# A change to a kernel

A Trainium2 kernel in raw Bass. Each change is traced through the code before it is run; then its result is given, and at the end why.

## The inputs

From the reference program:

~~~python
kernel_name = 'mk_seq_preln_d2_jaxref_r4_53f6dd'
~~~

The reference program's inputs, by name, type and shape:

~~~text
L0_attn_x: float32 [4, 1024, 256]
L0_attn_ln_w: float32 [256]
L0_attn_ln_b: float32 [256]
L0_attn_Wi: float32 [64, 256]
L0_attn_bi: float32 [64]
L0_attn_Wf: float32 [64, 256]
L0_attn_bf: float32 [64]
L0_attn_Wz: float32 [64, 256]
L0_attn_bz: float32 [64]
L0_attn_Wo: float32 [64, 256]
L0_attn_bo: float32 [64]
L0_attn_Wp: float32 [256, 64]
L0_attn_bp: float32 [256]
L0_ffn_w12: float32 [8, 1024, 256]
L0_ffn_w3: float32 [8, 256, 512]
L0_ffn_gate_w: float32 [8, 256]
L1_attn_Q: float32 [64, 256, 16]
L1_attn_K: float32 [64, 256, 16]
L1_attn_V: float32 [64, 256, 16]
L1_attn_W: float32 [256, 64, 16]
L1_ffn_gate_w: bfloat16 [32, 256]
L1_ffn_bias: float32 [32]
L1_ffn_W1: bfloat16 [32, 256, 128]
L1_ffn_W3: bfloat16 [32, 256, 128]
L1_ffn_W2: bfloat16 [32, 128, 256]
L1_ffn_sw1: bfloat16 [128, 256]
L1_ffn_sw3: bfloat16 [128, 256]
L1_ffn_sw2: bfloat16 [256, 128]
~~~

## The kernel

This version passes the check below. Parts that the changes do not touch are left out, as marked.

~~~python
from contextlib import ExitStack
import concourse.bass as bass
from concourse import mybir
F32 = mybir.dt.float32
F32R = mybir.dt.float32r
BF16 = mybir.dt.bfloat16
I32 = mybir.dt.int32
U32 = mybir.dt.uint32
ALU = mybir.AluOpType
ACT = mybir.ActivationFunctionType
AX_X = mybir.AxisListType.X
P = 128
EPS = 1e-5
# ... lines 14 to 25 left out
    def done(self, ins):
        ins.then_inc(self.sem, 1)
        self.n += 1
    def sync(self):
        at = self.base + self.n
        self.eng.wait_ge(self.sem, at if self.i is None else self.i * self.per + at)
def network(nc, x_in, a_params, w12T, w3T, gate0T, wqkT, wvT, woT, swT, bias1, ewT, out):
    B, S, D = x_in.shape
    T = B * S
    NT = T // P
    KD = D // P
# ... lines 37 to 39 left out
    NH, DQ = wqkT.shape[2], wqkT.shape[3] // 2
    N = (a_params.shape[1] - 3 * D - 4 - 2 * KD) // (4 * KD)
# ... lines 42 to 44 left out
    G = 4
    GT = G * P
    NG = T // GT
# ... lines 48 to 53 left out
    QT = S // P
    NC2 = S // 512
    ATT_SCALE = (DQ / D) / DQ
    Z_SCALE = (DQ / D) ** 0.5 * (D / DQ) ** 0.5 / NH
    x_tiles = x_in.rearrange("b (i p) d -> p (b i) d", p=P)
# ... lines 59 to 65 left out
    xT_d = nc.dram_tensor("xT3", (NG, P, KD, GT), F32).ap()
# ... lines 67 to 69 left out
    with ExitStack() as ctx:
# ... lines 71 to 91 left out
        shifts = sb("shifts", [P, NT])
# ... lines 93 to 106 left out
        X = place("X", [P, NT, D])
# ... lines 108 to 112 left out
        PS = ctx.enter_context(nc.psum_tensor("PS", [P, 8, 512], F32))
# ... lines 114 to 119 left out
        a_xT = place("a_xT", [P, KD, 2 * S])
        a_rows = [place(f"a_rows{n}", [P, G, D]) for n in range(2)]
# ... lines 122 to 125 left out
        a_par = place("a_par", [P, a_params.shape[1]])
        a_wT = a_par[:, 0:KD * 4 * N].rearrange("p (k g n) -> p k g n", k=KD, g=4)
        a_wpT = [a_par[:, KD * 4 * N + b * D:KD * 4 * N + (b + 1) * D] for b in range(2)]
        a_bp = a_par[:, KD * 4 * N + 2 * D:KD * 4 * N + 3 * D]
        a_bias = a_par[:, KD * 4 * N + 3 * D:KD * 4 * N + 3 * D + 4]
        a_lnw = a_par[:, KD * 4 * N + 3 * D + 4:KD * 4 * N + 3 * D + 4 + KD]
        a_lnb = a_par[:, KD * 4 * N + 3 * D + 4 + KD:KD * 4 * N + 3 * D + 4 + 2 * KD]
        a_xstat = place("a_xstat", [P, 2 * QT, 6])
        a_xmv = place("a_xmv", [P, 2 * QT, 2])
        a_var = place("a_var", [P, 2 * QT])
        a_rstd = [place(f"a_rstd{n}", [P, 2 * QT]) for n in range(2)]
        a_shift = [place(f"a_shift{n}", [P, 2 * QT]) for n in range(2)]
        a_tmp = place("a_tmp", [P, 2 * QT])
# ... lines 139 to 166 left out
        b_xT = [place(f"b_xT{j}", [P, KD, GT]) for j in range(2)]
# ... lines 168 to 246 left out
        r_xT = place("r_xT", [P, KD, GT])
# ... lines 248 to 268 left out
        d_sth = [place(f"d_sth{j}", [I1, GT]) for j in range(2)]
        d_sh = [place(f"d_sh{j}", [I1, GT]) for j in range(2)]
# ... lines 271 to 285 left out
        d_xT = [place(f"d_xT{g}", [P, KD, GT]) for g in range(NG)]
# ... lines 287 to 292 left out
        s_x = [sem(f"x_loaded{g}") for g in range(NG)]
# ... lines 294 to 298 left out
        s_aw = sem("a_weights_loaded")
        s_we = sem("small_weights_ready")
        s_axn = sem("a_xn_ready")
        s_atp = sem("a_xn_transposed")
        s_axT = sem("a_xT_ready")
        s_agate = sem("a_gate_ready")
        s_agev = sem("a_gate_taken")
        s_stat = sem("statistics_ready")
        s_abp = sem("a_bias_added")
# ... lines 308 to 416 left out
        def tile_of(t, n):
            return X[:, bass.ds(t + n, 1), :].rearrange("p a d -> p (a d)")
        RSQRT_STEPS = 11
        def rsqrt(dve, st, var, rstd, tmp):
            st.done(dve.tensor_scalar(tmp[:, :].bitcast(I32), var[:, :].bitcast(I32), 1, None, ALU.logical_shift_right))
            st.sync()
            st.done(dve.tensor_scalar(rstd[:, :].bitcast(I32), tmp[:, :].bitcast(I32), -1.0, float(0x5F3759DF),
                                      ALU.mult, ALU.add))
            for _ in range(3):
                st.sync()
                st.done(dve.tensor_tensor(tmp[:, :], rstd[:, :], rstd[:, :], ALU.mult))
                st.sync()
                st.done(dve.scalar_tensor_tensor(tmp[:, :], tmp[:, :], -0.5, var[:, :], ALU.mult, ALU.mult))
                st.sync()
                st.done(dve.scalar_tensor_tensor(rstd[:, :], tmp[:, :], 1.5, rstd[:, :], ALU.add, ALU.mult))
            st.sync()
# ... lines 433 to 441 left out
        def all_rstds(dve, st, t=0, n=NT):
            v = variances[:, bass.ds(t, n)]
            st.done(dve.tensor_scalar(v, v, 1.0, EPS, ALU.mult, ALU.add))
            st.sync()
            rsqrt(dve, st, v, rstds[:, bass.ds(t, n)], rstds_tmp[:, bass.ds(t, n)])
        def apply_norm(dve, t, rows, xn_ready):
            for q in range(G):
                dve.tensor_scalar(rows[:, q, :], tile_of(t, q), means[:, bass.ds(t + q, 1)], rstds[:, bass.ds(t + q, 1)],
                                  ALU.subtract, ALU.mult).then_inc(xn_ready, 1)
        def transpose_group(pe, bank, rows):
            for k in range(KD):
                for q in range(G):
                    ins = pe.transpose(PS[:, bank + k, q * P:(q + 1) * P], rows[:, q, k * P:(k + 1) * P], ident[:, :])
            return ins
# ... lines 456 to 482 left out
        FIRST_ORDER = [[f"X{k}" for k in range(KD * S // GT)]
                       + [f"M{n}" for n in range(len(CHUNKS))] + ["T"] + [f"N{n}" for n in range(4)]]
        def places(orders):
# ... lines 486 to 496 left out
        def batch_turns(b, route, nxt):
            before = list(places(FIRST_ORDER)[1])
            if route:
                for r in range(2):
                    before[r] += places(batch_order(False, True))[1][r] - places(batch_order(True, True))[1][r]
            each = places(batch_order(route, True))[1]
            assert places(FIRST_ORDER)[2] == 0 and places(batch_order(route, True))[2] == 0
            return [{name: (r, b * each[r] + (before[r] + 1 + n)) for name, (r, n) in table.items()}
                    for table in places(batch_order(route, nxt))[0]]
        def splits(b, hd=0):
            return isinstance(b, int) and b == 0 and hd < NH
        def v_split(a):
            return 2 * a + 1
        def qk_split(head):
            return head + 3 if head else 2
        def first_turns():
            return {name: (r, n + 1) for name, (r, n) in places(FIRST_ORDER)[0][0].items()}
        FIRST_V_BANK = 6
        SHARED_BANK = (3, 0)
        EARLY = 3
        def shared_bank(g):
            return SHARED_BANK[g % 2] if g < EARLY else 6
# ... lines 519 to 531 stand in the diff
                sp.dma_start(acc0[g * GT:(g + 1) * GT, :].rearrange("(q p) d -> p q d", p=P), X[:, g * G:(g + 1) * G, :]).then_inc(s_xs, 16)
            for e in range(E0):
                for k in range(KD):
                    sp.dma_start(b_w12T[:, k, e * 2 * H0:(e + 1) * 2 * H0], w12T[:, k, e * 2 * H0:(e + 1) * 2 * H0]).then_inc(s_bw, 16)
            sp.wait_ge(s_const, 2)
            sp.sem_inc(s_pass, 1)
            with sp.Fori(0, E1) as r:
                sp.dma_start(routed1[bass.ds(r * C1, C1), :].rearrange("(a p) d -> p a d", p=P), b_empty[:, :, :]).then_inc(s_dz, 16)
            for g in range(GP):
                store_x1(g)
            sp.wait_ge(s_ah, 2)
            for k in range(KH):
                sp.dma_start(b_w3T[:, k, :], w3T[:, k, :]).then_inc(s_bw3, 16)
# ... lines 545 to 549 left out
            for g in range(GP, NG):
# ... lines 551 to 569 left out
            def load_x(g):
                sp.dma_start(X[:, g * G:(g + 1) * G, :], acc0[g * GT:(g + 1) * GT, :].rearrange("(q p) d -> p q d", p=P)).then_inc(s_x[g], 16)
# ... lines 572 to 655 left out
            for b in range(1, B):
                batch_operands(b, True, b < B - 1)
            for h in range(2):
                sp.wait_ge(s_cw[h], NPAIR * 16 + (B - 1) * NPAIR * 32)
# ... lines 660 to 682 left out
            for j, (rows, loaded) in enumerate(((d_acc, s_x), (d_acc1, s_sum))):
                sp.wait_ge(s_dyst[j], 32 * (E1 // 2))
                for g in range(NG):
                    sp.dma_start(rows[:, g * G:(g + 1) * G, :],
                                 acc[j][g * GT:(g + 1) * GT, :].rearrange("(q p) d -> p q d", p=P)).then_inc(loaded[g], 16)
            sp.wait_ge(s_out, 16 * NG)
        @block.gpsimd
        def _(pool):
# ... lines 691 to 703 left out
                                           base=0, pattern=[[-1, P]], channel_multiplier=1))
            st.done(pool.affine_select(out=tri[:, :], in_=tri[:, :], compare_op=ALU.is_gt, fill=0.0,
                                       base=0, pattern=[[1, P]], channel_multiplier=-1))
            st.sync()
            pool.sem_inc(s_const, 1)
            st.done(pool.memset(b_empty[:, :, :], 0.0))
            st.done(pool.memset(b_tail[:, :], 0.0))
            st.sync()
            st.done(pool.iota(b_tail[:, TOK:TOK + 1].bitcast(U32), pattern=[[0, 1]], base=T, channel_multiplier=1))
            for a in range(C1 // P):
                st.done(pool.iota(b_empty[:, a, TOK:TOK + 1].bitcast(U32), pattern=[[0, 1]], base=T + a * P, channel_multiplier=1))
            st.sync()
            pool.sem_inc(s_const, 1)
# ... lines 717 to 723 stand in the diff
                pool.tensor_tensor(b_w12l[:, k, cols], b_w12T[:, k, cols], b_w12h[k][:, cols].bitcast(F32), ALU.subtract).then_inc(s_wpl, 1)
            for g in range(NG):
                n = g % RBUF
                pool.wait_ge(s_bslot, g + 1)
                for q in range(G):
                    for k in range(K0):
                        pool.indirect_dma_start(
                            routed0, bass.IndirectOffsetOnAxis(ap=b_slot[n][:, q, k:k + 1], axis=0),
                            b_rows[n][:, q, :], None).then_inc(s_scat[n], 16)
                if g:
                    pool.wait_ge(s_scat[(g - 1) % RBUF], (g - 1) // RBUF * (16 * G * K0) + 16 * G * K0)
                    pool.sem_inc(s_bxnf, 1)
# ... lines 736 to 739 left out
            def add_rows(n, r):
                if not (isinstance(n, int) and n == 0):
# ... lines 742 to 812 left out
            for dst, cols in ((r_gwT[:, :, :].rearrange("p k e -> p (k e)"), slice(0, KD * E1)),
                              (r_s1T[:, :, :, :].rearrange("p k a i -> p (k a i)"), slice(KD * E1, KD * E1 + KD * 2 * I1)),
                              (r_s2T[:, :], slice(KD * E1 + KD * 2 * I1, KD * E1 + KD * 2 * I1 + D))):
                pool.tensor_copy(dst, r_swb[:, cols]).then_inc(s_dcast, 1)
# ... lines 817 to 819 left out
            for b in range(1, B):
                batch_adds(b, True, b < B - 1)
# ... lines 822 to 825 left out
            def add_rows(e, half, q):
                j = q % 2
                if not (isinstance(half, int) and half == 0):
# ... lines 829 to 834 left out
            pool.wait_ge(s_dax, 16 * (NT + 2 * (C1 // P) + ZERO_PARTS))
            for q in range(EBUF):
                add_rows(q, q // 2, q)
            with pool.Fori(0, E1 // EBUF - 1) as i:
                for q in range(EBUF):
                    add_rows(i * EBUF + (q + EBUF), i * (EBUF // 2) + (EBUF // 2 + q // 2), q)
        @block.scalar
        def _(act):
            st = Steps(act, s_act)
            act.wait_ge(s_aw, 16)
            for h in range(2):
                st.done(act.activation(a_wpT[h], a_wpT[h], ACT.Copy, scale=0.5))
# ... lines 847 to 877 stand in the diff
                m = (a_fs, a_is, a_c[p])[n]
                act.activation(m[:, :], m[:, :], (ACT.Exp, ACT.Exp, ACT.Tanh)[n]).then_inc(s_aexp, 1)
            def take_xT(g):
                act.wait_ge(s_btp, g + 1)
                act.activation(b_xT[g % 2][:, :, :].rearrange("p k t -> p (k t)"),
                               PS[:, 6:8, :].rearrange("p a n -> p (a n)"), ACT.Copy).then_inc(s_bxT, 1)
            def router_exp(g):
                act.wait_ge(s_bgap, g + 1)
                act.activation(b_ex[:, :], b_gap[:, :], ACT.Exp).then_inc(s_bex, 1)
            def high_weights(k, half):
                act.wait_ge(s_bw, 16 * E0 * KD)
                for e in range(half * E0 // 2, (half + 1) * E0 // 2):
                    cols = slice(e * 2 * H0, (e + 1) * 2 * H0)
# ... lines 891 to 901 stand in the diff
            take_gates(0, 7)
            make_rows(1, 0)
            make_rows(1, 1)
            scan_exps(0, 2)
            take_gate_xT(1, 0)
            make_rows(1, 2)
            take_gate_xT(1, 1)
            make_rows(1, 3)
            take_gate_xT(1, 2)
            take_gate_xT(1, 3)
            take_gates(1, 0, 1, 2, 3)
            take_xT(0)
# ... lines 914 to 916 left out
            take_gates(1, 4, 5)
            router_exp(0)
            take_gates(1, 6, 7)
            scan_exps(1, 2)
            take_xT(1)
            for g in range(1, NG):
# ... lines 923 to 925 left out
                if g in (GP - 1, GP):
                    high_weights(1, g + 1 - GP)
# ... lines 928 to 937 left out
            def tanh_half(n, j):
                act.wait_ge(s_bh1, n + 1)
                act.activation(b_sg[:, j, :], PS[:, 2 * j, :], ACT.Tanh, scale=0.5).then_inc(s_bsg, 1)
# ... lines 941 to 943 left out
            def take_y(n, r):
                act.wait_ge(s_by, n + 1)
                act.wait_ge(s_btk, n + 3)
                if not (isinstance(n, int) and n < BY):
                    act.wait_ge(s_bst, n * 16 - 16 * (BY - 1))
                act.sem_inc(s_pass, 1)
                act.activation(b_y[:, r, :], PS[:, 6 + r % 2, 0:D], ACT.Identity, bias=zeros[:, 0:1],
                               scale=b_wt[:, r:r + 1]).then_inc(s_bye, 1)
            def tile_step(n, r):
                tanh_half(n, r % 2)
                take_hidden(n - 1, 1 - r % 2)
                if not (isinstance(n, int) and n == TILES0 - 1):
# ... lines 956 to 960 left out
            for n in range(1, BY + 1):
                tile_step(n, n % BY)
                if n <= ZERO_PARTS:
                    part = T // ZERO_PARTS
                    act.dma_start(acc[0][(n - 1) * part:n * part, :].rearrange("(q p) d -> p q d", p=P),
                                  zeros[:, :].rearrange("p (a d) -> p a d", a=1).broadcast_to([P, part // P, D])).then_inc(s_dax, 16)
# ... lines 967 to 972 left out
            take_y(TILES0 - 1, (TILES0 - 1) % BY)
            finish_stage(act, 1)
            for m in c_q2 + c_k2:
                st.done(act.activation(m[DQ:P, :], zeros[DQ:P, 0:1].broadcast_to([P - DQ, S]), ACT.Copy))
            st.sync()
            act.wait_ge(s_cset, 1)
            act.sem_inc(s_cset, 1)
            def high_qk(H, nth, h):
                act.wait_ge(s_cw[h], nth * 16 + 16)
                act.activation(c_st[h][0][:, :, :], c_stf[h][:, :, :], ACT.Copy).then_inc(s_wh, 1)
            def high_v(a):
                act.wait_ge(s_gwv, 32)
                cols = slice(a * 512, (a + 1) * 512)
                act.activation(c_wv[0][:, :, cols], c_wvf[:, :, cols], ACT.Copy).then_inc(s_wh, 1)
            def make_xn(batch, g):
                act.wait_ge(s_stat, g + 3 if isinstance(batch, int) and batch == 0 else 5)
                if g == 0 and not (isinstance(batch, int) and batch <= 1):
                    act.wait_ge(s_dxs, batch * 32 - 32)
                    act.sem_inc(s_pass, 1)
                for q in range(G):
                    t = batch * QT + (g * G + q)
                    act.activation(xn[g][:, q, :], tile_of(t, 0), ACT.Identity, bias=shifts[:, bass.ds(t, 1)],
                                   scale=rstds[:, bass.ds(t, 1)]).then_inc(s_cxn, 1)
            def rows_of(b, g, n):
                act.wait_ge(s_stat, b + 5)
                if not (isinstance(g, int) and g < 2):
                    act.wait_ge(s_scat[n], g * (8 * G * K1) + (SCAT0 - 8 * n * G * K1))
                act.sem_inc(s_pass, 1)
                for q in range(G):
                    t = g * G + q
                    act.activation(r_rows[n][:, q, 0:D], tile_of(t, 0), ACT.Identity, bias=shifts[:, bass.ds(t, 1)],
                                   scale=rstds[:, bass.ds(t, 1)]).then_inc(s_dxn, 1)
            def last_rows(n):
                act.wait_ge(s_stat, B + (5 + n))
                act.wait_ge(s_scat[n], (NG - 2 + n) * (8 * G * K1) + (SCAT0 - 8 * n * G * K1))
                act.sem_inc(s_pass, 1)
                for q in range(G):
                    t = (NG - 2 + n) * G + q
                    act.activation(r_rows[n][:, q, 0:D], tile_of(t, 0), ACT.Identity, bias=shifts[:, t:t + 1],
                                   scale=rstds[:, t:t + 1]).then_inc(s_dxn, 1)
            def take_xT(batch, g, table):
                for k in range(KD):
                    act.wait_ge(s_ctp, batch * (KD * S // GT) + (g * KD + k + 1))
                    act.activation(c_xT[0][:, k, g * GT:(g + 1) * GT], PS[:, 2 + table[f"X{g * KD + k}"][0], :], ACT.Copy).then_inc(s_cxh, 1)
            def take_v(batch, a, table):
                for t in range(QT):
                    r = table[f"V{a * QT + t}"][0]
                    act.wait_ge(s_cv, batch * (2 * QT) + (a * QT + t + 1))
                    act.activation(c_v[:, t, a * 512:(a + 1) * 512], PS[:, 2 + r, :], ACT.Copy).then_inc(s_turn[r], 1)
# ... lines 1022 to 1025 left out
            def take_max(H, table):
                act.wait_ge(s_cmT, H + 1)
                if not (isinstance(H, int) and H == 0):
                    act.wait_ge(s_cm, H * 16)
                r = table["T"][0]
                act.activation(c_mr[:, :], PS[0:QT, 2 + r, 0:P], ACT.Copy, scale=-1.0).then_inc(s_turn[r], 1)
            def take_y(H, pair, h, c, yT):
# ... lines 1033 to 1035 left out
                for a in range(2):
                    dst = yT[h * DQ:(h + 1) * DQ, c * 512:(c + 1) * 512].rearrange("p (n a q) -> p n a q", n=2, a=2)[:, :, a, :]
                    act.activation(dst, PS[a * DQ:(a + 1) * DQ, 6 + c, 0:256].rearrange("p (n q) -> p n q", n=2),
                                   ACT.Copy).then_inc(s_cyn, 1)
            def split_hi(H, h, c, part):
                cols = slice(c * 512, (c + 1) * 512)
                act.wait_ge(s_cqk, H * NC2 + (c + 1))
                dst, src = ((c_q1[h][DQ:P, cols], PS[0:DQ, 0, :]), (c_q1[h][0:DQ, cols], PS[0:DQ, 0, :]),
                            (c_k1[h][0:DQ, cols], PS[DQ:P, 0, :]))[part]
                act.activation(dst, src, ACT.Copy).then_inc(s_cqs, 1)
            def probabilities(H, h, m):
# ... lines 1047 to 1050 left out
                act.activation(c_p[:, P_AT[h][m]:P_AT[h][m] + WIDTH[m]], PS[:, ST_BANK[m % STB], skip:skip + WIDTH[m]], ACT.Exp,
                               scale=ATT_SCALE).then_inc(s_cP, 1)
            def take_rows_xT(g, table):
                if not (isinstance(g, int) and g == 0):
# ... lines 1055 to 1059 left out
            def take_logits(g, table):
                act.wait_ge(s_dsc, g + 1)
                r = table["U2"][0]
                act.activation(r_th[:, :, :].rearrange("p g e -> p (g e)"), PS[:, 2 + r, 0:G * E1], ACT.Tanh, scale=0.5).then_inc(s_turn[r], 1)
            def head_exps(b, hp, h, nxt, route, tables):
# ... lines 1065 to 1070 left out
                def splits_hi(c, *parts):
                    for part in parts * more:
                        split_hi(H + 2, h, c, part)
# ... lines 1074 to 1122 left out
            def first_hi(H, c):
                for part in range(3):
                    split_hi(H, H, c, part)
# ... lines 1126 to 1156 left out
            for b in range(1, B):
                batch_exps(b, True, b < B - 1)
# ... lines 1159 to 1164 left out
            def last_tanh(n):
# ... lines 1166 to 1168 left out
                act.activation(r_th[:, :, :].rearrange("p g e -> p (g e)"), PS[:, n, 0:G * E1], ACT.Tanh, scale=0.5).then_inc(s_dth, 1)
            def shared_tanh(g):
# ... lines 1171 to 1173 left out
                act.activation(d_sth[g % 2][:, :], PS[:, shared_bank(g), :], ACT.Tanh, scale=0.5).then_inc(s_dst, 1)
# ... lines 1175 to 1187 left out
            def tanh_half(e, j):
                act.wait_ge(s_deh, e + (EBUF + 1))
                act.activation(d_eth[:, j, :], PS[:, 2 + j, 0:C1], ACT.Tanh, scale=0.5).then_inc(s_deth, 1)
# ... lines 1191 to 1193 left out
            def take_y(e, half, q, reused=True):
# ... lines 1195 to 1199 left out
                for a in range(C1 // P):
                    act.activation(d_y[:, q % YBUF, a, :], PS[:, 4 + q % 2, a * D:(a + 1) * D], ACT.Identity,
                                   bias=zeros[:, 0:1], scale=d_gate[:, q, a:a + 1]).then_inc(s_dye, 1)
# ... lines 1203 to 1219 left out
                if e + 4 < E1:
                    cast_weights(e + 4, (e + 4) % EBUF, (e + 4) // EBUF)
                take_y(e - 2, (e - 2) // 2, (e - 2) % EBUF, e - 2 >= YBUF)
                take_hidden(e, e % 2)
                if e in LATE:
                    shared_tanh(LATE[e])
            for e in range(E1 - 2, E1):
                take_y(e, e // 2, e % EBUF)
            for g in range(NG):
                act.wait_ge(s_x4, g + 1)
                act.dma_start(out_rows[g * GT:(g + 1) * GT, :].rearrange("(q p) d -> p q d", p=P), X[:, g * G:(g + 1) * G, :]).then_inc(s_out, 16)
        @block.vector
# ... lines 1232 to 1256 stand in the diff
                st.sync()
                st.done(dve.tensor_tensor_scan(a_m[:, 1:], lf[:, :], li[:, :], 0.0, ALU.add, ALU.max))
                st.sync()
                st.done(dve.tensor_tensor(a_fs[:, :], a_m[:, 0:S], lf[:, :], ALU.add))
                st.sync()
                st.done(dve.tensor_tensor(a_fs[:, :], a_fs[:, :], a_m[:, 1:], ALU.subtract))
                st.sync()
                dve.sem_inc(s_ascan, 1)
                st.done(dve.tensor_tensor(a_is[:, :], li[:, :], a_m[:, 1:], ALU.subtract))
                st.sync()
                dve.sem_inc(s_ascan, 1)
            def scan_cells(p):
                dve.wait_ge(s_agev, p * 8 + 6)
                dve.wait_ge(s_aexp, p * 3 + 2)
                st.done(dve.tensor_tensor(a_is[:, :], a_is[:, :], a_z[:, :], ALU.mult))
                st.sync()
                st.done(dve.tensor_tensor_scan(a_c[p][:, :], a_fs[:, :], a_is[:, :], 0.0, ALU.mult, ALU.add))
                st.sync()
                dve.sem_inc(s_ascan, 1)
            def make_h(p):
                dve.wait_ge(s_agev, p * 8 + 8)
                dve.wait_ge(s_aexp, p * 3 + 3)
                st.done(dve.scalar_tensor_tensor(a_h[p][:, :], a_o[:, :], 1.0, a_c[p][:, :], ALU.add, ALU.mult))
                st.sync()
# ... lines 1281 to 1287 stand in the diff
                    if n:
                        dve.wait_ge(s_x1, p * (2 * QT) + n)
                        st.done(dve.bn_stats(a_stat[:, n - 1, :], tile_of(p * (2 * QT), n - 1)))
            def pair_moments(p):
                dve.wait_ge(s_x1, p * (2 * QT) + 2 * QT)
                st.done(dve.bn_stats(a_stat[:, 2 * QT - 1, :], tile_of(p * (2 * QT), 2 * QT - 1)))
                collect_moments(dve, st, p * (2 * QT), 2 * QT, a_stat, a_mv)
                all_rstds(dve, st, p * (2 * QT), 2 * QT)
            def low_weights(k, e):
                dve.wait_ge(s_wh, (1 - k) * E0 + (e + 1))
                cols = slice(e * 2 * H0, (e + 1) * 2 * H0)
                dve.tensor_tensor(b_w12l[:, k, cols], b_w12T[:, k, cols], b_w12h[k][:, cols].bitcast(F32), ALU.subtract).then_inc(s_wdl, 1)
# ... lines 1300 to 1330 left out
            def place_pair(g):
# ... lines 1332 to 1340 left out
                st.done(dve.tensor_tensor(b_rows[n][:, :, GAP], b_den[:, :], b_rows[n][:, :, SECOND], ALU.subtract))
                dve.wait_ge(s_bpre, g + 1)
                pre = PS[:, 2 + g % 2, 256:256 + G * E0].rearrange("p (g e) -> p g e", g=G)
                for k in range(K0):
                    st.done(dve.tensor_tensor(b_tmp[:, :, k, :], b_oh[:, :, k, :], pre, ALU.mult))
                st.sync()
                dve.sem_inc(s_bpr, 1)
                st.done(dve.tensor_tensor(b_sum[:, :], b_sum[:, :], b_gsum[:, :], ALU.add))
                st.done(dve.tensor_reduce(b_pos[:, :, :].rearrange("p g k -> p (g k)"),
                                          b_tmp[:, :, :, :].rearrange("p g k e -> p (g k) e"), AX_X, ALU.add))
                st.sync()
                st.done(dve.scalar_tensor_tensor(b_slot[n][:, :, :], idx, float(REGION), b_pos[:, :, :], ALU.mult, ALU.add))
# ... lines 1353 to 1360 stand in the diff
            add_projections(0, range(2 * QT))
            pair_moments(0)
            rows_of(0)
            rows_of(1)
            scan_states(1)
            choose_pair(0)
            place_pair(0)
            scan_cells(1)
            rows_of(2)
            make_h(1)
            rows_of(3)
            choose_pair(1)
            place_pair(1)
# ... lines 1374 to 1379 left out
            for g in range(GP - 1, NG):
                choose_pair(g)
                if g >= GP:
                    low_weights(1, 2 * (g - GP) + 1)
                place_pair(g)
                if g < NG - 1:
                    low_weights(1, 2 * (g + 1 - GP))
# ... lines 1387 to 1433 left out
            def tile_step(n, r):
# ... lines 1435 to 1441 left out
                if not (isinstance(n, int) and n == TILES0 - 1):
                    low_rows(n + 1, 1 - j)
                if not (isinstance(n, int) and n < BY):
# ... lines 1445 to 1464 left out
            def moments(g):
                for q in range(G):
                    st.done(dve.bn_stats(stat[:, q, :], tile_of(g * G, q)))
                collect_moments(dve, st, g * G, G, stat, mv)
            def ready_rstds(t, n):
# ... lines 1470 to 1473 left out
                dve.sem_inc(s_stat, 1)
            late_var, late_rstd, late_tmp = variances[:, QT:NT], rstds[:, QT:NT], rstds_tmp[:, QT:NT]
            def late_root(n):
                st.sync()
                if n == 0:
                    st.done(dve.tensor_scalar(late_var, late_var, 1.0, EPS, ALU.mult, ALU.add))
# ... lines 1480 to 1489 left out
                else:
                    st.done(dve.scalar_tensor_tensor(shifts[:, QT:NT], means[:, QT:NT], -1.0, late_rstd, ALU.mult, ALU.mult))
                    st.sync()
                    dve.sem_inc(s_stat, 1)
            def load_moments(g):
                dve.wait_ge(s_x[g], 32)
# ... lines 1496 to 1500 left out
            def low_xT(batch, g, table):
                for k in range(KD):
                    r = table[f"X{g * KD + k}"][0]
                    dve.wait_ge(s_cxh, batch * (KD * S // GT) + (g * KD + k + 1))
                    dve.tensor_tensor(c_xT[1][:, k, g * GT:(g + 1) * GT], PS[:, 2 + r, :],
                                      c_xT[0][:, k, g * GT:(g + 1) * GT].bitcast(F32), ALU.subtract).then_inc(s_turn[r], 1)
            def split_lo(H, h, c, k):
                cols = slice(c * 512, (c + 1) * 512)
                dst, rows, hi = ((c_q2[h][0:DQ, cols], slice(0, DQ), c_q1[h]), (c_k1[h][DQ:P, cols], slice(DQ, P), c_k1[h]))[k]
                dve.wait_ge(s_cqs, H * 6 + (c * 3 + k + 2))
                dve.tensor_tensor(dst, PS[rows, 0, :], hi[0:DQ, cols].bitcast(F32), ALU.subtract).then_inc(s_cks, 1)
# ... lines 1512 to 1515 left out
            def low_v(a):
                dve.wait_ge(s_wh, 2 * E0 + v_split(a))
                cols = slice(a * 512, (a + 1) * 512)
                dve.tensor_tensor(c_wv[1][:, :, cols], c_wvf[:, :, cols], c_wv[0][:, :, cols].bitcast(F32), ALU.subtract).then_inc(s_wdl, 1)
            def maximum(H, n, table, name):
# ... lines 1521 to 1523 left out
                dst, src = c_max[:, t:t + 1], PS[:, 2 + bank, 0:w]
                dve.wait_ge(s_cS, H * len(CHUNKS) + (n + 1))
                if (t + 1) * P > (c + 1) * 512:
                    dve.tensor_reduce(dst, src, AX_X, ALU.max).then_inc(s_turn[bank], 1)
# ... lines 1528 to 1532 left out
                dve.tensor_tensor_reduce(src, src, c_maskq[:, 512 - w:512], 1.0, dst if c else BIG, ALU.add, ALU.max, dst).then_inc(s_turn[bank], 1)
# ... lines 1534 to 1546 left out
            def normalise_last(H, pair, yT):
                dve.wait_ge(s_cyn, pair * (4 * NC2) + 6 * NC2)
                for c in range(NC2):
                    cols = slice(c * 512, (c + 1) * 512)
                    dve.wait_ge(s_cD, H + (3 + c + 1))
                    dve.tensor_tensor(yT[DQ:P, cols], yT[DQ:P, cols], PS[DQ:P, 4 + c, :], ALU.mult).then_inc(s_cym, 1)
            def add_z(b, pair, units, table):
                for n in units:
                    r = table[f"Z{n}"][0]
                    dve.wait_ge(s_cz, pair * (QT // 2) + (n + 1 + QT))
                    x = X[:, bass.ds(b * QT + 2 * n, 2), :].rearrange("p a d -> p (a d)")
# ... lines 1558 to 1622 left out
            def head_steps(b, hp, h, nxt, route, tables):
# ... lines 1624 to 1632 left out
                def maxima_ahead(*chunks):
                    for n in chunks * more:
                        maximum(H + 2, n, table, "N")
# ... lines 1636 to 1697 left out
            def batch_steps(b, route, nxt):
# ... lines 1699 to 1712 left out
                else:
                    columns = ident[:, :].rearrange("p (g s) -> p g s", s=32)[:, :, 0:NC2]
                    dve.wait_ge(s_cxh, B * (KD * S // GT))
# ... lines 1716 to 1767 left out
            for n in range(4):
                maximum(1, n, first_turns(), "N")
            batch_steps(0, False, True)
            for b in range(1, B):
                batch_steps(b, True, b < B - 1)
# ... lines 1773 to 1779 left out
            def shared_add(g):
                for n in range(G // 2):
                    x = X[:, g * G + 2 * n:g * G + 2 * n + 2, :].rearrange("p a d -> p (a d)")
# ... lines 1783 to 1814 left out
            def gate_hidden(e, q, eighth, ahead):
# ... lines 1816 to 1821 left out
                if ahead:
                    low_rows(e + 2, (q + 2) % EBUF, eighth * (EBUF // 2) + (q + 2) // 2, not isinstance(e, int) or e + 2 >= EBUF)
# ... lines 1824 to 1840 left out
            for sums, loaded, count, ready in ((d_acc, s_x, 48, None), (d_acc1, s_sum, 16 * (E1 // EBUF) + 16, s_x4)):
                for g in range(NG):
                    dve.wait_ge(loaded[g], count)
                    x = X[:, g * G:(g + 1) * G, :].rearrange("p q d -> p (q d)")
                    if ready is None:
                        st.done(dve.tensor_tensor(x, x, sums[:, g * G:(g + 1) * G, :].rearrange("p q d -> p (q d)"), ALU.add))
                    else:
                        if g == 0:
                            st.sync()
                            dve.sem_inc(s_pass, 1)
                        dve.tensor_tensor(x, x, sums[:, g * G:(g + 1) * G, :].rearrange("p q d -> p (q d)"), ALU.add).then_inc(s_x4, 1)
        @block.tensor
# ... lines 1853 to 1874 stand in the diff
            def projections(p, tiles):
                pe.wait_ge(s_ah, p + 1)
                for n in tiles:
                    b, t = n // QT, n % QT
                    if n >= 2 or p:
                        pe.wait_ge(s_x1, p * (2 * QT) + (n - 1))
                    else:
                        pe.wait_ge(s_axT, GP * KD)
                    pe.matmul(PS[:, 4 + n % 2, 0:D], a_h[p][:, t * P:(t + 1) * P], a_wpT[b], start=True, stop=True).then_inc(s_ay, 1)
            def router_transposes(g):
                pe.wait_ge(s_bxn, g * G + G)
                if g:
                    pe.wait_ge(s_bxT, g)
                transpose_group(pe, 6, b_rows[g % RBUF]).then_inc(s_btp, 1)
            def router_scores(g):
# ... lines 1890 to 1892 left out
                else:
                    pe.wait_ge(s_agev, 8)
                for q in range(G):
                    for k in range(KD):
                        ins = pe.matmul(PS[:, 2 + g % 2, q * E0:(q + 1) * E0], b_xT[g % 2][:, k, q * P:(q + 1) * P], b_gwT[:, k, :],
                                        start=(k == 0), stop=(k == KD - 1))
                ins.then_inc(s_bsc, 1)
            def count_before(g):
                pe.wait_ge(s_boh, g + 1)
                for q in range(G):
                    dst = PS[:, 2 + g % 2, 256 + q * E0:256 + (q + 1) * E0]
                    pe.matmul(dst, onesb[:, :], b_sum[:, :], start=True, stop=False)
                    for r in range(q):
# ... lines 1906 to 1914 stand in the diff
                if g + 1 < GP:
                    gate_transposes(1, g + 1)
            gates(1, 0, 1, 2, 3)
            pe.wait_ge(s_gwv, 16)
            router_transposes(0)
            router_scores(0)
            gates(1, 4, 5)
            count_before(0)
            gates(1, 6, 7)
            router_transposes(1)
            router_scores(1)
            for g in range(1, NG):
# ... lines 1927 to 1942 left out
            def transpose_rows(n, half, j):
                pe.wait_ge(s_bin[j], half * 16 + 16)
                if not (isinstance(n, int) and n == 0):
# ... lines 1946 to 1995 left out
            last = TILES0 - 1
            transpose_hidden(last, last % 2)
            second_layer(last, last % 2, expert_of(last))
# ... lines 1999 to 2008 left out
            def transpose_x(batch, g, table):
                pe.wait_ge(s_cxn, batch * QT + (g + 1) * G)
                for k in range(KD):
                    r, turn = table[f"X{g * KD + k}"]
# ... lines 2013 to 2022 left out
            def values(batch, a, table, tiles=range(QT)):
# ... lines 2024 to 2027 left out
            def project(H, nth, h, step):
                c, n = step // len(parts), step % len(parts)
                w, x = parts[n]
                if step == 0 and isinstance(H, int) and H < NH:
# ... lines 2032 to 2034 left out
                if n == 0 and not (isinstance(H, int) and H * 4 + 2 * c == 0):
# ... lines 2036 to 2053 left out
            def scores_t(H, h, m):
# ... lines 2055 to 2057 left out
                q = slice(c * 512 + off - skip, (c + 1) * 512)
# ... lines 2059 to 2073 left out
            def outputs(H, nth, h, m):
# ... lines 2075 to 2079 left out
                for a in range(2):
# ... lines 2081 to 2083 left out
                    first, n = (tiles[0] - t0), len(tiles)
                    if n == 2:
                        at = P_AT[h][m] + first * P
                        moving = c_p[:, at:at + 3 * P].rearrange("p (n q) -> p n q", n=3)[:, 0:3:2, :]
                        dst = PS[a * DQ:(a + 1) * DQ, 6 + c, 0:256].rearrange("p (n q) -> p n q", n=2)
                    else:
                        moving = c_p[:, P_AT[h][m] + first * P:P_AT[h][m] + (first + 1) * P]
                        dst = PS[a * DQ:(a + 1) * DQ, 6 + c, P:2 * P]
                    ins = pe.matmul(dst, c_vh[h][:, j, :], moving, start=(j == 0), stop=(t0 == 2 + a))
# ... lines 2093 to 2129 left out
            def count_before3(g, bank):
                pe.wait_ge(s_doh, g + 1)
                for q in range(G):
                    dst = PS[:, bank, q * E1:(q + 1) * E1]
                    pe.matmul(dst, onesb[:, :], r_sum[:, :], start=True, stop=False)
                    for r in range(q):
                        pe.matmul(dst, onesb[:, :], r_ohs[:, r, :], start=False, stop=False)
                    ins = pe.matmul(dst, tri[:, :], r_ohs[:, q, :], start=False, stop=True)
                ins.then_inc(s_dpre, 1)
            def head_products(b, hp, h, nxt, route, tables):
# ... lines 2140 to 2148 left out
                def maxima_ahead(*chunks):
                    for n in chunks * more:
                        scores(H + 2, h, n, table[f"N{n}"])
# ... lines 2152 to 2205 left out
                if fetch:
                    for k in range(KD):
                        r, turn = table[f"X{KD + k}"]
# ... lines 2209 to 2276 left out
            for k in range(KD):
                r, turn = table[f"X{k}"]
# ... lines 2279 to 2283 left out
            for k in range(KD, 2 * KD):
                r, turn = table[f"X{k}"]
# ... lines 2286 to 2298 left out
            for n in range(2):
                scores(1, 1, n, table[f"N{n}"])
            first_values(15)
            for n in range(2, 4):
                scores(1, 1, n, table[f"N{n}"])
# ... lines 2304 to 2308 left out
            for b in range(1, B):
                batch_products(b, True, b < B - 1)
            pe.wait_ge(s_cks, B * NH * 4)
# ... lines 2312 to 2346 left out
            for n in (QT // 2 - 2, QT // 2 - 1):
                r, turn = batch_turns(B - 1, True, False)[NH][f"Z{n}"]
# ... lines 2349 to 2413 left out
def kernel(**inputs):
# ... lines 2415 to 2424 left out
    gates = rows(_np.stack([w.T for w in (Wf, Wi, Wz, Wo)], axis=1))
# ... lines 2426 to 2429 left out
    packed = {
        'x': x,
        'a_params': _np.concatenate([flat(gates), wp[0], wp[1], _np.tile(bp, (P, 1)), biases, rows(ln_w), rows(ln_b)], axis=1),
# ... lines 2433 to 2454 left out
~~~

## The check

Each version is built for the chip and then run in the instruction-level simulator with its race detector on. The run must end, and the outputs must be finite and agree with the reference within bounds. A version can fail by a data race, a semaphore race, a deadlock, NaN or inf, wrong values, a read of memory that it has not written, or a refusal by the build. The simulator fills memory that was never written with NaN and refuses most reads of bytes that still belong to an earlier tile.

## Change 1, to the kernel above

~~~diff
--- before.py
+++ after.py
@@ -519,13 +519,16 @@
         LATE = {4 + 5 * n: EARLY + n for n in range(NG - EARLY)}
         ZERO_PARTS = 4
         GP = 2 * S // GT
+        SCAN_GROUPS = ((0, 2, 1, 3), (0, 1, 2, 3))
+        GATES = ((0, 2, 1, 3, 4, 5, 6, 7), tuple(range(8)))
         LO_DVE = 6
         @block.sync
         def _(sp):
-            for c in range(NG):
+            for c in SCAN_GROUPS[0]:
                 sp.dma_start(X[:, c * G:(c + 1) * G, :], x_tiles[:, c * G:(c + 1) * G, :]).then_inc(s_x[c], 16)
-                if c == GP - 1:
-                    sp.dma_start(a_par[:, :], a_params).then_inc(s_aw, 16)
+            sp.dma_start(a_par[:, :], a_params).then_inc(s_aw, 16)
+            for c in range(GP, NG):
+                sp.dma_start(X[:, c * G:(c + 1) * G, :], x_tiles[:, c * G:(c + 1) * G, :]).then_inc(s_x[c], 16)
             sp.dma_start(b_gwT[:, :, :], gate0T).then_inc(s_gwv, 16)
             def store_x1(g):
                 sp.wait_ge(s_x1, (g + 1) * G)
@@ -717,7 +720,8 @@
             pool.wait_ge(s_aw, 16)
             for n in range(NT):
                 pool.wait_ge(s_axn, n + 1)
-                pool.tensor_tensor(tile_of(0, n), tile_of(0, n), a_bp, ALU.add).then_inc(s_abp, 1)
+                t = n // (2 * QT) * (2 * QT) + SCAN_GROUPS[n // (2 * QT)][n // G % GP] * G + n % G
+                pool.tensor_tensor(tile_of(0, t), tile_of(0, t), a_bp, ALU.add).then_inc(s_abp, 1)
             def low_weights(k, e):
                 pool.wait_ge(s_wh, (1 - k) * E0 + (e + 1))
                 cols = slice(e * 2 * H0, (e + 1) * 2 * H0)
@@ -847,31 +851,35 @@
             st.done(act.activation(a_hbo[:, :], a_bias[:, 3:4], ACT.Copy, scale=0.5))
             st.sync()
             act.sem_inc(s_we, 1)
-            def make_rows(p, g):
-                if p == 0 and g == 0:
-                    act.wait_ge(s_stat, 1)
-                if p == 1 and g == 0:
-                    act.wait_ge(s_stat, 2)
-                if p * GP + g >= 2:
-                    act.wait_ge(s_atp, p * GP + (g - 1))
+            def make_rows(p, i):
+                g = SCAN_GROUPS[p][i]
+                if p == 0 and i % 2 == 0:
+                    act.wait_ge(s_stat, 1 + i // 2)
+                if p == 1 and i == 0:
+                    act.wait_ge(s_stat, 3)
+                if p * GP + i >= 2:
+                    act.wait_ge(s_atp, p * GP + (i - 1))
                 for q in range(G):
                     n = g * G + q
-                    act.activation(a_rows[g % 2][:, q, :], tile_of(p * (2 * QT), n), ACT.Identity, bias=a_shift[p][:, n:n + 1],
-                                   scale=a_rstd[p][:, n:n + 1]).then_inc(s_axn, 1)
-            def take_gate_xT(p, g):
-                act.wait_ge(s_atp, p * GP + (g + 1))
+                    m = i * G + q
+                    act.activation(a_rows[i % 2][:, q, :], tile_of(p * (2 * QT), n), ACT.Identity, bias=a_shift[p][:, m:m + 1],
+                                   scale=a_rstd[p][:, m:m + 1]).then_inc(s_axn, 1)
+            def take_gate_xT(p, i):
+                g = SCAN_GROUPS[p][i]
+                act.wait_ge(s_atp, p * GP + (i + 1))
                 if p == 1:
                     act.wait_ge(s_agate, 8)
                 for k in range(KD):
-                    act.activation(a_xT[:, k, g * GT:(g + 1) * GT], PS[:, 6 - 2 * (g % 2) * (1 - p) + k, :], ACT.Identity,
+                    act.activation(a_xT[:, k, g * GT:(g + 1) * GT], PS[:, 6 - 2 * (i % 2) * (1 - p) + k, :], ACT.Identity,
                                    bias=a_lnb[:, k:k + 1], scale=a_lnw[:, k:k + 1]).then_inc(s_axT, 1)
-            def take_gates(p, *halves):
-                for n in halves:
+            def take_gates(p, *places):
+                for i in places:
+                    n = GATES[p][i]
                     g, c = n // 2, n % 2
-                    act.wait_ge(s_agate, p * 8 + (n + 1))
+                    act.wait_ge(s_agate, p * 8 + (i + 1))
                     dst = (a_lf[p], a_li[p], a_z, a_o)[g]
                     fn = (ACT.Identity, ACT.Identity, ACT.Tanh, ACT.Tanh)[g]
-                    act.activation(dst[:, c * 512:(c + 1) * 512], PS[:, n % (4, 2)[p], :], fn,
+                    act.activation(dst[:, c * 512:(c + 1) * 512], PS[:, i % (4, 2)[p], :], fn,
                                    bias=a_hbo[:, 0:1] if g == 3 else a_bias[:, g:g + 1], scale=0.5 if g == 3 else 1.0).then_inc(s_agev, 1)
             def scan_exps(p, n):
                 act.wait_ge(s_ascan, p * 3 + (n + 1))
@@ -891,11 +899,14 @@
                     act.activation(b_w12h[k][:, cols], b_w12T[:, k, cols], ACT.Copy).then_inc(s_wh, 1)
             make_rows(0, 0)
             make_rows(0, 1)
-            for g in range(GP):
-                take_gate_xT(0, g)
-                if g + 2 < GP:
-                    make_rows(0, g + 2)
-            take_gates(0, *range(6))
+            take_gate_xT(0, 0)
+            take_gate_xT(0, 1)
+            make_rows(0, 2)
+            make_rows(0, 3)
+            take_gate_xT(0, 2)
+            take_gates(0, 0)
+            take_gate_xT(0, 3)
+            take_gates(0, *range(1, 6))
             scan_exps(0, 0)
             take_gates(0, 6)
             scan_exps(0, 1)
@@ -1232,25 +1243,27 @@
         def _(dve):
             st = Steps(dve, s_dve)
             st.done(dve.memset(a_m[:, 0:1], 0.0))
-            def x_statistics(p):
-                for n in range(2 * QT):
-                    if n % G == 0:
-                        dve.wait_ge(s_x[p * GP + n // G], 16)
-                    st.done(dve.bn_stats(a_xstat[:, n, :], tile_of(p * (2 * QT), n)))
+            def x_statistics(p, first, last):
+                part = slice(first * G, last * G)
+                for i in range(first, last):
+                    g = SCAN_GROUPS[p][i]
+                    dve.wait_ge(s_x[p * GP + g], 16)
+                    for q in range(G):
+                        st.done(dve.bn_stats(a_xstat[:, i * G + q, :], tile_of(p * (2 * QT), g * G + q)))
                 st.sync()
                 dve.memset(rtmp[:, :], 0.0)
-                for n in range(2 * QT):
+                for n in range(first * G, last * G):
                     st.done(dve.bn_aggr(a_xmv[:, n, :], a_xstat[:, n, :]))
                 st.sync()
-                st.done(dve.tensor_scalar(a_var[:, :], a_xmv[:, :, 1], 1.0 + EPS, EPS * EPS, ALU.mult, ALU.add))
-                st.sync()
-                rsqrt(dve, st, a_var, a_rstd[p], a_tmp)
-                st.done(dve.scalar_tensor_tensor(a_shift[p][:, :], a_xmv[:, :, 0], -1.0, a_rstd[p][:, :], ALU.mult, ALU.mult))
+                st.done(dve.tensor_scalar(a_var[:, part], a_xmv[:, part, 1], 1.0 + EPS, EPS * EPS, ALU.mult, ALU.add))
+                st.sync()
+                rsqrt(dve, st, a_var[:, part], a_rstd[p][:, part], a_tmp[:, part])
+                st.done(dve.scalar_tensor_tensor(a_shift[p][:, part], a_xmv[:, part, 0], -1.0, a_rstd[p][:, part], ALU.mult, ALU.mult))
                 st.sync()
                 dve.sem_inc(s_stat, 1)
             def scan_states(p):
                 lf, li = a_lf[p], a_li[p]
-                dve.wait_ge(s_agev, p * 8 + 2)
+                dve.wait_ge(s_agev, p * 8 + (3, 2)[p])
                 st.done(dve.tensor_scalar(lf[:, :], lf[:, :], -20.0, 20.0, ALU.max, ALU.min))
                 dve.wait_ge(s_agev, p * 8 + 4)
                 st.done(dve.tensor_scalar(li[:, :], li[:, :], -20.0, 20.0, ALU.max, ALU.min))
@@ -1281,7 +1294,7 @@
                 dve.sem_inc(s_ah, 1)
             def add_projections(p, tiles):
                 for n in tiles:
-                    dve.wait_ge(s_abp, p * (2 * QT) + (n + 1))
+                    dve.wait_ge(s_abp, p * (2 * QT) + (n + 1) if p else 2 * QT)
                     dve.wait_ge(s_ay, p * (2 * QT) + (n + 1))
                     dve.tensor_tensor(tile_of(p * (2 * QT), n), PS[:, 4 + n % 2, 0:D], tile_of(p * (2 * QT), n),
                                       ALU.add).then_inc(s_x1, 1)
@@ -1353,8 +1366,9 @@
                 st.sync()
                 dve.sem_inc(s_bslot, 1)
             st.done(dve.memset(b_sum[:, :], 0.0))
-            x_statistics(0)
-            x_statistics(1)
+            x_statistics(0, 0, 2)
+            x_statistics(0, 2, 4)
+            x_statistics(1, 0, 4)
             scan_states(0)
             scan_cells(0)
             make_h(0)
@@ -1853,22 +1867,23 @@
         def _(pe):
             pe.wait_ge(s_const, 1)
             pe.wait_ge(s_we, 1)
-            def gate_transposes(p, g):
-                pe.wait_ge(s_axn, p * (GP * G) + G * (g + 1))
-                if p * GP + g >= 2:
-                    pe.wait_ge(s_axT, (p * GP + (g - 1 + p)) * KD)
-                transpose_group(pe, 6 - 2 * (g % 2) * (1 - p), a_rows[g % 2]).then_inc(s_atp, 1)
-            def gates(p, *halves):
-                pe.wait_ge(s_axT, (p * GP + GP) * KD)
-                for n in halves:
+            def gate_transposes(p, i):
+                pe.wait_ge(s_axn, p * (GP * G) + G * (i + 1))
+                if p * GP + i >= 2:
+                    pe.wait_ge(s_axT, (p * GP + (i - 1 + p)) * KD)
+                transpose_group(pe, 6 - 2 * (i % 2) * (1 - p), a_rows[i % 2]).then_inc(s_atp, 1)
+            def gates(p, *places):
+                for i in places:
+                    n = GATES[p][i]
                     g, c, banks = n // 2, n % 2, (4, 2)[p]
-                    if n >= banks:
-                        pe.wait_ge(s_agev, p * 8 + (n - banks + 1))
+                    pe.wait_ge(s_axT, (p * GP + (GP if p or c else 2)) * KD)
+                    if i >= banks:
+                        pe.wait_ge(s_agev, p * 8 + (i - banks + 1))
                     elif p:
                         pe.wait_ge(s_agev, 8)
                     for b in range(2):
                         for k in range(KD):
-                            ins = pe.matmul(PS[b * N:(b + 1) * N, n % banks, :], a_wT[:, k, g, :],
+                            ins = pe.matmul(PS[b * N:(b + 1) * N, i % banks, :], a_wT[:, k, g, :],
                                             a_xT[:, k, b * S + c * 512:b * S + (c + 1) * 512],
                                             start=(k == 0), stop=(k == KD - 1))
                     ins.then_inc(s_agate, 1)
@@ -1906,9 +1921,13 @@
                         pe.matmul(dst, onesb[:, :], b_ohs[:, r, :], start=False, stop=False)
                     ins = pe.matmul(dst, tri[:, :], b_ohs[:, q, :], start=False, stop=True)
                 ins.then_inc(s_bpre, 1)
-            for g in range(GP):
-                gate_transposes(0, g)
-            gates(0, *range(8))
+            gate_transposes(0, 0)
+            gate_transposes(0, 1)
+            gates(0, 0)
+            gate_transposes(0, 2)
+            gates(0, 1)
+            gate_transposes(0, 3)
+            gates(0, *range(2, 8))
             gate_transposes(1, 0)
             for g in range(GP):
                 projections(0, range(g * 4, g * 4 + 4))
~~~

### Trace

1. The diff, hunk by hunk.
 - Constants: `SCAN_GROUPS` and `GATES` are new. In sync, the first four X loads go in order 0,2,1,3, then `a_par` (`s_aw`), then loads 4 to NG-1.
 - Pool: the bias add on `s_abp` picks tile `t` through `SCAN_GROUPS`.
 - Scalar: `make_rows`, `take_gate_xT` and `take_gates` are indexed by place. `s_stat` thresholds become 1, 2 and 3. The call order changes.
 - Vector: `x_statistics(p, first, last)` works on slices of `a_var`, `a_rstd`, `a_shift` and `a_xmv`. It is called three times, each call ending in `dve.sem_inc(s_stat, 1)`. The `lf` clamp waits for 3 when p=0. `add_projections(0, ..)` waits for 16 on `s_abp`.
 - Tensor: `gate_transposes` and `gates` go by place, with a `s_axT` wait per gate. The calls are interleaved.

2. Sizes. `take_gates` takes two halves of 512, so S=1024, QT=8 and GP=4. `PS[:, 6:8]` flattened against KD planes of GT gives KD=2. A pair has 16 tiles, in four groups of G=4.

3. Does each load and statistic meet the same group? `x_statistics(0,0,2)` waits `s_x[0]` then `s_x[2]`, and fills stat columns 0-3 and 4-7. `make_rows(0,1)` has g=2: it reads tiles 8-11 with `m` = 4-7. Columns and tiles agree. `x_statistics(0,2,4)` fills 8-15 from groups 1 and 3, and `make_rows(0,2)` waits for `s_stat` 1+1=2. For p=1 the order is natural and the wait is 3. Each slice of `a_shift` and `a_rstd` is written, synced and signalled before its reader.

4. Does the Pool add bias to a tile before its rows were read? `s_axn` counts in place order. For n=4: `t` = 0 + SCAN_GROUPS[0][1]*4 + 0 = 8, the tile whose row activation is the fifth increment. n=8 gives tile 4 and n=15 gives tile 15. For n=16, `t`=16. The statistics of a tile precede its row through `s_stat`. In `add_projections(0, ..)`, tile n could be biased out of order, but `2 * QT` requires all 16; p=1 stays at 16+n+1.

5. Gate transposes and banks for p=0. Place 0 writes banks 6,7; place 1 writes 4,5; place 2 writes 6,7 again with `s_axT` >= (2-1)*2 = 2, which is after place 0 was taken; place 3 needs 4, after place 1. The `a_rows[i % 2]` reuse at place 2 waits for `s_atp` >= 1, place 3 for 2. Closed by those counts.

6. Does `gates(0, 0)` read an `a_xT` column not yet written? n=0, c=0: columns 0-511 (group 0) and 1024-1535 (group 2). The wait is 2*KD=4, two groups taken, and place order 0,2 makes them exactly those. Place 1 is n=2, also c=0. Place 2 is n=1, c=1, with `s_axT` >= 8, all groups. Meanwhile ACT writes groups 1 and 3, which are disjoint columns.

7. Is there a cycle between PE and ACT? PE: T0, T1, gate place 0, T2, place 1, T3, places 2-7. ACT: rows 0,1, take 0, take 1, rows 2,3, take 2 (`s_atp` 3), gate 0 (`s_agate` 1), take 3 (`s_atp` 4), gates 1-5. T3 needs `s_axn` 16 and `s_axT` 4, both issued before ACT's take 3. Place 4 reuses bank 0 and waits for `s_agev` >= 1, available after ACT's gate 0. Nothing circular appears.

8. Scan inputs. In place order, `lf` gets halves at places 0 and 2 and `li` at 1 and 3. So `lf` is complete at `s_agev` 3 and `li` at 4, matching `(3, 2)[p]` and `p * 8 + 4`. For p=1 the order is lf,lf,li,li: 10 and 12. Places 4,5 are z and 6,7 are o, so the waits of 6 and 8 still hold.

9. `s_stat` changes its total: two increments from the statistics become three. Who else waits on it? `make_xn`: `act.wait_ge(s_stat, g + 3 if isinstance(batch, int) and batch == 0 else 5)`. `rows_of`: `b + 5`. `last_rows`: `B + (5 + n)`. None is touched by the diff.

10. Old count: `x_statistics` gave 1 and 2, so the wait of 3 by `make_xn(0, 0)` was met by the next `dve.sem_inc(s_stat, 1)`, the one closing `ready_rstds`; group 1 needed 4, and the late root supplied 5. New count: `x_statistics(1, 0, 4)` itself brings 3, long before the first mixture stage. The first `ready_rstds` brings 4, the next 5, the late root 6. Every later wait is therefore met one step early.

11. Is `make_xn(0, 0)` ordered by something else? It reads `tile_of(t, 0)` of X, `shifts` and `rstds`, and its printed body has no other wait for batch 0 (the `s_dxs` wait skips batch <= 1). X is refilled by `load_x(g)`, which raises `s_x[g]` to 32; only the Vector engine's `load_moments` waits for that before computing moments and roots. `finish_stage(act, 1)` is earlier in program order and its body is left out, as is the exact call site; but its place after the first stage cannot stand for the completion of later Vector roots. The `s_cset` wait shown has threshold 1 and concerns Pool or Vector setup, not the roots. The Trainium skill's overview page says engines run in parallel and synchronise only through semaphores, so the stale threshold leaves ACT's reads unordered with the Vector writes of `rstds` and `shifts`, and with the DMA into X.

12. The same holds later: `make_xn(0, 1)` waits for 4, now the signal of group 0; later batches wait for 5, now the signal of group 1 rather than the late root, so `rstds[:, QT:NT]` and `shifts[:, QT:NT]` are unguarded.

13. Kind of failure. All `s_stat` increments printed come from one engine in order, so this is no ambiguity of increments. An early read of `shifts` might also meet unwritten bytes, since no earlier writer is printed, which would show as an unwritten read. Certain on every schedule is the missing order between accesses, which a race detector reports. The gate reordering itself is sound; the forecast is a data race at `make_xn`, with an unwritten read of `shifts` as the nearest rival.

Verdict before the run: it fails with a data race (chance of passing: 4 in 100).

### Result

The version read memory that it had not written, or went out of bounds.

~~~text
RuntimeError: Attempt to read data for sbuf tensor shifts (id: 23) accessed memory that's uninitialized
~~~

## Trying a fix

Steps 9 to 11 found it: `shifts` in the message is read by `make_xn` after a third early `s_stat` increment. The repair keeps the early total at two, so every later threshold stands; `s_ascan` already follows the second pair's synced statistics.

~~~diff
--- before.py
+++ after.py
@@ -857,5 +857,5 @@
                     act.wait_ge(s_stat, 1 + i // 2)
                 if p == 1 and i == 0:
-                    act.wait_ge(s_stat, 3)
+                    act.wait_ge(s_ascan, 1)
                 if p * GP + i >= 2:
                     act.wait_ge(s_atp, p * GP + (i - 1))
@@ -1261,5 +1261,6 @@
                 st.done(dve.scalar_tensor_tensor(a_shift[p][:, part], a_xmv[:, part, 0], -1.0, a_rstd[p][:, part], ALU.mult, ALU.mult))
                 st.sync()
-                dve.sem_inc(s_stat, 1)
+                if p == 0:
+                    dve.sem_inc(s_stat, 1)
             def scan_states(p):
                 lf, li = a_lf[p], a_li[p]
~~~

The two parts of pair 0 raise `s_stat` to 1 and 2, and `make_xn`, `rows_of` and `last_rows` again count the signals they counted before. `make_rows(1, 0)` is safe because `scan_states(0)` raises `s_ascan` only after `x_statistics(1, 0, 4)` has synced. No deadlock is added, since `scan_exps(0, 0)` and `scan_exps(0, 1)` already precede that call on the Scalar engine. The remaining risk is a second fault hidden by the first; the printed gate order shows none. Chance of passing: 91 in 100.

The patched version passed the check.

The run confirms that the patched version passes; it was not run on a chip. The patch cures the fault: `s_stat` again stands at two after the statistics. It gives up no overlap, since `scan_exps(0, 0)` and `scan_exps(0, 1)` already hold the Scalar engine before `make_rows(1, 0)`, so the new wait on `s_ascan` adds no order. That `make_xn` made the reported read is likely, not shown: the message names no instruction.

## Why change 1 failed

The rule comes from the code: a threshold counts every earlier increment. Before the change, the wait in `make_xn(0, 0)` needed one increment more than the statistics gave, raised after a later Vector result. A chip could compute wrong values: the Trainium skill's architecture page says engines run in parallel and synchronise only through semaphores, so stale bias and scale could be used. Not run there.

The trace in hindsight. Steps 9 to 12 reached the stale thresholds; step 13 chose the wrong kind of failure. It called a missing order "certain on every schedule" and demoted the unwritten read to a rival that "might" occur. That ranking was assumed. When the first read of a buffer loses its only guard, the unwritten bytes can be met before any overlapping pair exists to report. The printed lines made that the likelier first report, though the left-out body of `finish_stage` keeps it from being certain.

Step 10's "the one closing `ready_rstds`" rests partly on lines left out. Step 11's "the DMA into X" is likewise not shown to race: `finish_stage` may order it. Step 11's account of `s_cset`, as a matter of Pool or Vector setup, is also unsupported, because the lines that raise it to 1 are left out. Step 12's later waits are stale in the failing version, but that nothing else guards their reads rests on lines left out; the patched version leaves their numbers alone and makes them right again by restoring the count beneath them.

To carry over. When a change adds an increment to a counting semaphore, recount every later wait on it, on all engines, including functions the diff leaves alone. If the wait now met early guards the first read of a buffer, an unwritten read may be reported before a race.
